# A change to a kernel

A Trainium2 kernel in raw Bass. Each change is traced through the code before it is run; then its result is given, and at the end why.

## The inputs

From the reference program:

~~~python
kernel_name = 'mk_prb_d1_jaxref_r8_5cb91b'
~~~

The reference program's inputs, by name, type and shape:

~~~text
L0_attn_x: float32 [16, 256, 128]
L0_attn_Wq: float32 [128, 128]
L0_attn_bq: float32 [128]
L0_attn_Wk: float32 [128, 128]
L0_attn_bk: float32 [128]
L0_attn_Wv: float32 [128, 128]
L0_attn_bv: float32 [128]
L0_attn_Wo: float32 [128, 128]
L0_attn_bo: float32 [128]
L0_attn_rel_k: float32 [257, 8]
L0_attn_rel_v: float32 [257, 8]
L0_ffn_W1: float32 [512, 128]
L0_ffn_b1: float32 [512]
L0_ffn_W2: float32 [128, 512]
L0_ffn_b2: float32 [128]
~~~

## The kernel

This version passes the check below. Parts that the changes do not touch are left out, as marked.

~~~python
import math
from contextlib import ExitStack
import numpy as np
import concourse.bass as bass
from concourse import mybir
F32 = mybir.dt.float32
F16 = mybir.dt.float16
BF16 = mybir.dt.bfloat16
U32 = mybir.dt.uint32
ALU = mybir.AluOpType
ACT = mybir.ActivationFunctionType
X_AXIS = mybir.AxisListType.X
B, S, D = 16, 256, 128
H = 16
HD = D // H
M = 128
NREL = 2 * M + 1
FF = 4 * D
P = 128
TOK = B * S
KH = S // P
FT = FF // P
G, HH = 4, 4
PARTS = 3
KR = PARTS * 32
QN = 32
NQB = S // QN
# ... lines 28 to 30 left out
COLS = H * QN
CH = 4
NCH = TOK // (CH * P)
VD = HH * HD
VC = 2 * VD + 1
RC = 2 * HD + 1
# ... lines 37 to 42 left out
NU = 2 * S - P
# ... lines 44 to 46 left out
def wait(eng, sem, value):
    if isinstance(value, int) and value <= 0:
        return
    eng.wait_ge(sem, value)
def layer_kernel(nc, x, wqT, bq, wkT, bk, wvT, bv, woT, bo, rel_kT, rel_v, w1T, b1, w2T, b2, out):
    ctx = ExitStack()
    with ctx:
        def sb(name, shape, dt):
            return ctx.enter_context(nc.sbuf_tensor(name, shape, dt))
        def sem(name):
            return ctx.enter_context(nc.semaphore(name))
# ... lines 58 to 60 left out
        y_dram = nc.dram_tensor("y_dram", (P, TOK // P, D), F32, kind="Internal").ap()
        identf = sb("identf", [P, P], F32)
        identb = sb("identb", [P, P], BF16)
        negid = sb("negid", [P, P], BF16)
# ... lines 65 to 69 left out
        qrel = sb("qrel", [KR, H, J, 8 * Q0], F16)
# ... lines 71 to 73 left out
        gv = sb("gv", [P, NU, RC], F16)
# ... lines 75 to 92 left out
        xT = carve([2, CH * P])
# ... lines 94 to 100 left out
        gvraw = attT[:, :, :].rearrange("p b s -> p (b s)")[:, 0:NU * HD].rearrange("p (u d) -> p u d", d=HD)
# ... lines 102 to 108 left out
        wqkv = in_xr(3 * D).rearrange("p (w n) -> p w n", w=3)
        bvb, bobb, bo2b, onesf = in_xr(D), in_xr(D), in_xr(D), in_xr(P)
        w16 = in_xr(2 * FF, F16).rearrange("p (w n) -> p w n", w=2)
        hf = in_xr(2 * CH * P).rearrange("p (s n) -> p s n", s=2)
# ... lines 113 to 115 left out
        bcol = sb("bcol", [P, 2 + FT], F32)
# ... lines 117 to 126 left out
        shift = sb("shift", [P, 2, CH], F32)
        neghalf = sb("neghalf", [P, 2 * CH], F32)
# ... lines 129 to 132 left out
        obd = sb("obd", [P, 2, G, HH, HD], F32)
        obd_flat = obd[:, :, :, :, :].rearrange("p s g h d -> p (s g h d)")
        stats = obd_flat[:, 0:2 * CH * 6].rearrange("p (s t n) -> p s t n", s=2, t=CH)
        mv = obd_flat[:, 2 * CH * 6:2 * CH * 9].rearrange("p (s t n) -> p s t n", s=2, t=CH)
        obd2 = sb("obd2", [P, 2, 2, G, HH, HD], F16)
        obd3 = sb("obd3", [P, 4, G, HH, HD], F16)
        rrden = sb("rrden", [P, QH], F32)
        rsum = sb("rsum", [P, QH, HD], F32)
        ps_s = ctx.enter_context(nc.psum_tensor("ps_s", [P, 2, KH, COLS], F32))
        ps_t = ctx.enter_context(nc.psum_tensor("ps_t", [P, 512], F32))
        ps_o = ctx.enter_context(nc.psum_tensor("ps_o", [P, 512], F32))
        ps_r = ctx.enter_context(nc.psum_tensor("ps_r", [P, 512], F32))
        ps_y = ctx.enter_context(nc.psum_tensor("ps_y", [P, 512], F32))
        q_out = [sem(f"q_out{i}") for i in range(BG)]
        nat_out = [sem(f"nat_out{i}") for i in range(2)]
# ... lines 148 to 154 stand in the diff
    return t.rearrange("s (h d) (a n c) -> s a h d n c", d=HD, a=BG, n=NQB)[1 if s == 2 else 0, bg]
def load_rel_queries(eng, v, qb, bg):
    for s in range(PARTS):
        src = query_source(v["qr_dram"], s, bg)
        for k in range(4):
            rows = slice(32 * s + HD * k, 32 * s + HD * k + HD)
            own = src.rearrange("h d n c -> d h n c")[:, :, bass.ds(qb, 1), 64 * k:64 * k + 64][:, :, 0, :]
            eng.dma_start(v["qrel"][rows, :, k, :], own).then_inc(v["qrel_in"], 16)
def load_queries(eng, v, qb, bg):
    for s in range(PARTS):
        src = query_source(v["q_dram"], s, bg)
        for k in range(4):
            rows = slice(32 * s + HD * k, 32 * s + HD * k + HD)
            own = src.rearrange("(g k) d n c -> k d g n c", k=HH)[k, :, :, bass.ds(qb, 1), :][:, :, 0, :]
            eng.dma_start(v["qbd"][rows, bg, :, k, :], own).then_inc(v["q_in"][bg], 16)
def stack_keys(eng, v, i, signal):
    cols = bass.ds(i * (2 * CH * P), 2 * CH * P)
# ... lines 172 to 179 stand in the diff
    for s in range(2):
        dst = v["q_dram"][s].rearrange("p (a n x c) -> a x p n c", a=BG, n=NQB, x=2)[bg, part]
        eng.dma_start(dst, v["q_nat"][i][:, s, :, :, :].rearrange("p n b q -> p n (b q)")).then_inc(v["nat_out"][i % 2], 16)
def save_queries(eng, v, bg, s):
# ... lines 184 to 189 stand in the diff
            for x in range(2):
                ins = nc.tensor.matmul(bank[:, P * t:P * t + P], v["hid"][:, x, f, P * t:P * t + P],
                                       v["w16"][:, 1, P * f:P * f + P], start=(f == 0 and x == 0 and t == 0),
                                       stop=False, skip_group_check=True)
        if hid_used is not None:
            ins.then_inc(hid_used, 1)
def add_bias(nc, v, bank, which):
    return nc.tensor.matmul(bank.rearrange("p (t n) -> p t n", t=CH), v["pick"][0:64, :],
                            v["bhl"][0:64, which, :].rearrange("p (o n) -> p o n", o=1).to_broadcast([64, CH, D]),
                            start=False, stop=True, skip_group_check=True)
def pair_words(v, x, q, n):
    src = v["qrel"][:, :, :, :].rearrange("p h j c -> p (h j c)").bitcast(U32).rearrange("p (m x q) -> p x q m", m=H * J, x=4)
# ... lines 202 to 206 left out
def build_first(nc, v):
# ... lines 208 to 210 left out
    w16, hf, xT16, bhl, pick = v["w16"], v["hf"], v["xT16"], v["bhl"], v["pick"]
    x_sb, xn, xT, hid = v["x_sb"], v["xn"], v["xT"], v["hid"]
    q_hi, q_lo, k_hi, k_lo = v["q_hi"], v["q_lo"], v["k_hi"], v["k_lo"]
    e4, v_sb, gv, gvraw, eraw = v["e4"], v["v_sb"], v["gv"], v["gvraw"], v["eraw"]
    wqkv, bvb, bobb, bo2b, onesf, bcol = v["wqkv"], v["bvb"], v["bobb"], v["bo2b"], v["onesf"], v["bcol"]
    wthr, wneg = v["wthr"], v["wneg"]
    w1_sb, wabs, wdiv, rcol = v["w1_sb"], v["wabs"], v["wdiv"], v["rcol"]
    stats, mv, vare, rstd, shift, neghalf = v["stats"], v["mv"], v["vare"], v["rstd"], v["shift"], v["neghalf"]
# ... lines 219 to 225 stand in the diff
        def sem(name):
            return ctx.enter_context(nc.semaphore(name))
        w_in, b_in, row_in, ff_in, pad_in = sem("w_in"), sem("b_in"), sem("row_in"), sem("ff_in"), sem("pad_in")
        x_in = [sem(f"x_in{i}") for i in range(4)]
        relv_out, gv_in, pads_ready, e_in = sem("relv_out"), sem("gv_in"), sem("pads_ready"), sem("e_in")
        ones_ready, ident_ready, zero_ready = sem("ones_ready"), sem("ident_ready"), sem("zero_ready")
        dve_step, zero_q = sem("dve_step"), sem("zero_q")
        wabs_ready, gamma_ready = sem("wabs_ready"), sem("gamma_ready")
        w1_ready, w2_ready = sem("w1_ready"), sem("w2_ready")
        var_ready, power_ready, rstd_ready, xn_ready = sem("var_ready"), sem("power_ready"), sem("rstd_ready"), sem("xn_ready")
        xnT_ready, xT_ready = sem("xnT_ready"), sem("xT_ready")
        q_ready, k_ready, v_ready = sem("q_ready"), sem("k_ready"), sem("v_ready")
        nat_hi_ready, nat_lo_ready = sem("nat_hi_ready"), sem("nat_lo_ready")
# ... lines 239 to 252 stand in the diff
            return [g for g, members in enumerate(GROUPS) if c in members][0]
        @block.sync
        def _(sp):
            half = TOK // P // 2
            sp.dma_start(x_sb[:, 0:CH, :], x_t[:, 0:CH, :]).then_inc(x_in[0], 16)
            sp.dma_start(wqkv[:, 0, :], v["wqT"]).then_inc(w_in, 16)
            sp.dma_start(x_sb[:, CH:2 * CH, :], x_t[:, CH:2 * CH, :]).then_inc(x_in[1], 16)
            sp.dma_start(wqkv[:, 1, :], v["wkT"]).then_inc(w_in, 16)
            sp.dma_start(wqkv[:, 2, :], v["wvT"]).then_inc(w_in, 16)
            sp.dma_start(bcol[:, 0:1], v["bq"].rearrange("(p o) -> p o", o=1)).then_inc(b_in, 16)
            sp.dma_start(bcol[:, 1:2], v["bk"].rearrange("(p o) -> p o", o=1)).then_inc(b_in, 16)
            with nc.allow_non_contiguous_dma(reason="512 bias values"):
                sp.dma_start(bcol[:, 2:2 + FT], v["b1"].rearrange("(t p) -> p t", p=P)).then_inc(b_in, 16)
            for t, src in ((bvb, "bv"), (bobb, "bo"), (bo2b, "b2")):
                sp.dma_start(t, v[src].rearrange("(o d) -> o d", o=1).to_broadcast([P, D])).then_inc(row_in, 16)
            sp.dma_start(x_sb[:, 2 * CH:half, :], x_t[:, 2 * CH:half, :]).then_inc(x_in[2], 16)
            sp.dma_start(x_sb[:, half:, :], x_t[:, half:, :]).then_inc(x_in[3], 16)
            sp.dma_start(relv_dram[0:PAD, :], v["rel_v"][0:1, :].to_broadcast([PAD, HD])).then_inc(relv_out, 16)
            sp.dma_start(relv_dram[PAD:PAD + NREL, :], v["rel_v"][:, :]).then_inc(relv_out, 16)
            sp.dma_start(relv_dram[PAD + NREL:2 * S, :],
                         v["rel_v"][NREL - 1:NREL, :].to_broadcast([2 * S - PAD - NREL, HD])).then_inc(relv_out, 16)
            sp.wait_ge(relv_out, 48)
            win = bass.AP(tensor=relv_dram.tensor, offset=0, ap=[[HD, P], [1, NU * HD]])
            sp.dma_start(gvraw.rearrange("p u d -> p (u d)"), win).then_inc(gv_in, 16)
            sp.wait_ge(pads_ready, 2)
            for s in range(PARTS):
                for j in range(J):
                    r0, c0 = 32 * s + HD * j, PAD - (J - 1) + j
                    sp.dma_start(eraw[r0:r0 + HD, c0:c0 + NREL], v["rel_kT"]).then_inc(e_in, 16)
# ... lines 282 to 285 left out
            def keys(i):
                sp.wait_ge(klo_ready, 2 * i + 2)
# ... lines 288 to 294 stand in the diff
            queries(1)
            for s, ready in enumerate((qhi_ready, qlo_ready)):
                sp.wait_ge(ready, NCH // 2)
# ... lines 298 to 300 left out
            sp.wait_ge(zero_q, 2)
# ... lines 302 to 309 left out
            sp.wait_ge(qhi_ready, NCH)
            save_queries(sp, v, 1, 0)
        @block.scalar
        def _(act):
            act.dma_start(w1_sb[:, 0, :], v["w1T"]).then_inc(ff_in, 16)
            act.dma_start(w1_sb[:, 1, :].rearrange("p (t n) -> p t n", t=FT),
                          v["w2T"].rearrange("(t p) n -> p t n", p=P)).then_inc(ff_in, 16)
            with nc.allow_non_contiguous_dma(reason="end rows of rel_k"):
                for end in range(2):
                    src = bass.AP(tensor=v["rel_kT"].tensor, offset=end * (NREL - 1), ap=[[0, KR // HD], [NREL, HD], [1, 1]])
                    act.dma_start(rcol[:, end:end + 1], src).then_inc(pad_in, 16)
            def copy_xT(c):
                act.wait_ge(xnT_ready, c + 1)
                wait(act, v_ready, c - 1)
                nc.scalar.activation(xT[:, c % 2, :], ps_t[:, :], ACT.Copy).then_inc(xT_ready, 1)
# ... lines 325 to 332 stand in the diff
            def query_high(c):
                act.wait_ge(q_ready, c + 1)
# ... lines 335 to 341 left out
                nc.scalar.activation(q_nat[c // 2][:, 0, :, 2 * (c % 2):2 * (c % 2) + 2, :], natural(ps_o[:, :]),
                                     ACT.Identity, bias=bcol[:, 0:1]).then_inc(nat_hi_ready, 1)
            def normalize(c):
                act.wait_ge(rstd_ready, group_of(c) + 1)
                wait(act, xnT_ready, c - 1)
                for t in range(CH):
# ... lines 348 to 353 stand in the diff
            act.wait_ge(b_in, 48)
            for c in range(NCH):
                if c < NCH - 1:
# ... lines 357 to 361 left out
                for f in range(FT):
                    hidden(c, f)
                act.wait_ge(k_ready, c + 1)
                nc.scalar.activation(k_hi[:, tiles(c, CH * P)], ps_r[:, :], ACT.Identity,
                                     bias=bcol[:, 1:2]).then_inc(khi_ready, 1)
                if c < NCH - 1:
                    copy_xT(c + 1)
# ... lines 369 to 378 stand in the diff
        def _(pool):
            nc.gpsimd.memset(identf[:, :], 0.0).then_inc(zero_ready, 1)
# ... lines 381 to 383 left out
            nc.gpsimd.affine_select(out=identf[:, :], in_=identf[:, :], compare_op=ALU.not_equal, fill=1.0, base=0,
                                    pattern=[[-1, P]], channel_multiplier=1).then_inc(ident_ready, 1)
            pool.wait_ge(ones_ready, 2)
            def inverse_deviation(g):
                members = GROUPS[g]
                pool.wait_ge(var_ready, g + 1)
                own = slice(members[0] % 2, members[0] % 2 + len(members))
                nc.gpsimd.tensor_tensor(rstd[:, own, :].rearrange("p a t -> p (a t)"),
                                        vare[:, own, :].rearrange("p a t -> p (a t)"),
                                        neghalf[:, 0:CH * len(members)], ALU.pow).then_inc(power_ready, 1)
                pool.wait_ge(power_ready, g + 1)
                nc.gpsimd.tensor_tensor(shift[:, own, :].rearrange("p a t -> p (a t)"),
                                        mv[:, own, :, :].rearrange("p a t n -> p (a t) n")[:, :, 0],
                                        rstd[:, own, :].rearrange("p a t -> p (a t)"), ALU.mult).then_inc(rstd_ready, 1)
            def residues(part, s, c):
                pool.wait_ge((nat_hi_ready, nat_lo_ready)[s], c + 1)
                own = part.rearrange("p (n j x q y) -> p n j x q y", n=NQB, j=J, x=B // 2, y=2)[:, :, :, c, :, :]
                for b in range(2):
                    ins = nc.gpsimd.tensor_copy(own[:, :, :, :, b],
                                                q_nat[c // 2][:, s, :, 2 * (c % 2) + b, :].rearrange("p n (q j) -> p n j q", j=J))
                return ins
            def hidden_low(c, f):
# ... lines 406 to 414 stand in the diff
                hidden_low(c, 0)
                hidden_low(c, 1)
                if c % 2 == 0 and c + 2 < NCH:
# ... lines 418 to 421 left out
                if c == E_CHUNK:
                    pool.wait_ge(qlo_ready, c + 1)
# ... lines 424 to 433 stand in the diff
                    for part in range(2):
                        half_pair(nc, v, 0, part)
        @block.vector
        def _(dve):
# ... lines 438 to 442 left out
            def sums(c):
                for t in range(CH):
                    last = nc.vector.bn_stats(stats[:, c % 2, t, :], x_sb[:, c * CH + t, :])
                return last
            def variance(g, last):
                step(last)
                own = slice(GROUPS[g][0] % 2, GROUPS[g][0] % 2 + len(GROUPS[g]))
                st, m = (t[:, own, :, :].rearrange("p a t n -> p (a t) n") for t in (stats, mv))
                nc.vector.tensor_tensor(m[:, :, 0], st[:, :, 1], st[:, :, 4], ALU.add)
                nc.vector.tensor_tensor(m[:, :, 1], st[:, :, 1], st[:, :, 4], ALU.subtract)
                step(nc.vector.tensor_tensor(m[:, :, 2], st[:, :, 2], st[:, :, 5], ALU.add))
                nc.vector.tensor_scalar(m[:, :, 0], m[:, :, 0], -0.5, None, ALU.mult)
                nc.vector.tensor_scalar(m[:, :, 2], m[:, :, 2], 1.0 / D, LN_EPS, ALU.mult, ALU.add)
                step(nc.vector.tensor_tensor(m[:, :, 1], m[:, :, 1], m[:, :, 1], ALU.mult))
                nc.vector.scalar_tensor_tensor(out=vare[:, own, :].rearrange("p a t -> p (a t)"), in0=m[:, :, 1], scalar=0.25,
                                               in1=m[:, :, 2], op0=ALU.mult, op1=ALU.add).then_inc(var_ready, 1)
            def low_input(c):
                dve.wait_ge(xhi_ready, c + 1)
                nc.vector.tensor_tensor(xT16[:, c % 2, 1, :], ps_t[:, :], xT16[:, c % 2, 0, :], ALU.subtract).then_inc(xlo_ready, 1)
            def query_low(c):
                dve.wait_ge(nat_hi_ready, c + 1)
                for b in range(2):
                    hi, lo = (q_nat[c // 2][:, s, :, 2 * (c % 2) + b, :] for s in range(2))
                    ins = nc.vector.scalar_tensor_tensor(
                        out=lo, in0=ps_o[:, S * b:S * b + S].rearrange("p (n q) -> p n q", q=QN),
                        scalar=bcol[:, 0:1], in1=hi, op0=ALU.add, op1=ALU.subtract)
                ins.then_inc(nat_lo_ready, 1)
            def add_hidden(c):
                dve.wait_ge(f_ready, c + 1)
                nc.vector.tensor_tensor(x_sb[:, tiles(c), :], ps_f.rearrange("p (t n) -> p t n", t=CH),
# ... lines 473 to 478 stand in the diff
                dve.wait_ge(khi_ready, c + 1)
                nc.vector.scalar_tensor_tensor(
                    out=k_lo[:, tiles(c, CH * P)], in0=ps_r[:, :], scalar=bcol[:, 1:2],
                    in1=k_hi[:, tiles(c, CH * P)], op0=ALU.add, op1=ALU.subtract).then_inc(klo_ready, 1)
            def values(c):
                dve.wait_ge(v_ready, c + 1)
                v4 = ps_y[:, :].rearrange("p (t g e) -> p t g e", t=CH, g=G)
                v_hi = v_sb[:, tiles(c), :, 0:VD]
                nc.vector.tensor_copy(v_hi, v4).then_inc(v_copied, 1)
                dve.wait_ge(v_copied, 2 * c + 1)
                nc.vector.tensor_tensor(v_sb[:, tiles(c), :, VD + 1:VC], v4, v_hi, ALU.subtract).then_inc(v_copied, 1)
            step(nc.vector.memset(hmask[:, :], 0.0))
            for h in range(HH):
                nc.vector.memset(hmask[32 * h:32 * h + 32, h:h + 1], 1.0)
# ... lines 493 to 500 stand in the diff
            variance(0, sums(0))
            dve.wait_ge(ff_in, 32)
            for w in range(2):
                last = nc.vector.tensor_reduce(wabs[:, w:w + 1], w1_sb[:, w, :], X_AXIS, ALU.add,
# ... lines 505 to 509 left out
            step(nc.vector.tensor_scalar(wdiv[:, :], ps_f[:, 0:2], 1.0 / (FF * D), Q_EPS, ALU.mult, ALU.add))
            step(nc.vector.tensor_scalar(wthr[:, 0:2], wdiv[:, :], 0.5, None, ALU.mult))
            step(nc.vector.tensor_scalar(wthr[:, 2:4], wdiv[:, :], -0.5, None, ALU.mult))
            def ternary(w, signal):
                step(nc.vector.tensor_scalar(wneg[:, w, :], w1_sb[:, w, :], wthr[:, 2 + w:3 + w], None, ALU.is_lt))
                nc.vector.scalar_tensor_tensor(out=w16[:, w, :], in0=w1_sb[:, w, :], scalar=wthr[:, w:w + 1],
                                               in1=wneg[:, w, :], op0=ALU.is_gt, op1=ALU.subtract).then_inc(signal, 1)
# ... lines 517 to 525 left out
            nc.vector.tensor_tensor(bhl[32:64, 0, :], bo2b[32:64, :], bhl[32:64, 0, :], ALU.subtract)
            nc.vector.tensor_tensor(bhl[32:64, 1, :], bvb[32:64, :], bhl[32:64, 1, :], ALU.subtract).then_inc(bias_ready, 1)
            dve.wait_ge(b_in, 48)
            def next_sums(c):
# ... lines 530 to 534 left out
                if c + 3 < NCH:
# ... lines 536 to 538 left out
            for c in range(NCH):
                if c > 0:
                    next_sums(c)
# ... lines 542 to 547 stand in the diff
                    hidden_low(c, f)
# ... lines 549 to 555 stand in the diff
                    mid = PAD + M
                    nc.vector.tensor_copy(eraw[:, 0:mid], rcol[:, 0:1].to_broadcast([KR, mid])).then_inc(pads_ready, 1)
                    nc.vector.tensor_copy(eraw[:, mid:], rcol[:, 1:2].to_broadcast([KR, EW - mid])).then_inc(pads_ready, 1)
        @block.tensor
        def _(pe):
            def transpose(c):
                pe.wait_ge(xn_ready, c + 1)
                wait(pe, xlo_ready, c)
                for t in range(CH):
                    ins = nc.tensor.transpose(ps_t[:, P * t:P * t + P], xn[:, c % 2, t, :], identf[:, :])
# ... lines 566 to 571 stand in the diff
                ins.then_inc(h_ready, 1)
            def down(c, f):
                if f == 0:
# ... lines 575 to 580 stand in the diff
            pe.wait_ge(ident_ready, 1)
            transpose(0)
            pe.wait_ge(w_in, 48)
            for c in range(NCH):
                pe.wait_ge(xT_ready, c + 1)
                wait(pe, nat_lo_ready, c)
                nc.tensor.matmul(ps_o[:, :], wqkv[:, 0, :], xT[:, c % 2, :], start=True, stop=True).then_inc(q_ready, 1)
                if c == 0:
                    pe.wait_ge(w1_ready, 1)
# ... lines 590 to 595 stand in the diff
                        pe.wait_ge(bias_ready, 1)
                    down(c - 1, 0)
                    down(c - 1, 1)
                up(c, 2)
                if c > 0:
                    down(c - 1, 2)
                    down(c - 1, 3)
                    add_bias(nc, v, ps_f, 0).then_inc(f_ready, 1)
                up(c, 3)
                wait(pe, klo_ready, c)
# ... lines 606 to 618 stand in the diff
    s0, p32, rsum = v["s0"], v["p32"], v["rsum"]
    attT, xr, mx, mcol = v["attT"], v["xr"], v["mx"], v["mcol"]
    obd2, obd3 = v["obd2"], v["obd3"]
    rmask, obd, rrden, hmask, sel = v["rmask"], v["obd"], v["rrden"], v["hmask"], v["sel"]
    identb, negid = v["identb"], v["negid"]
    ps_s, ps_o, ps_r, ps_y = v["ps_s"], v["ps_o"], v["ps_r"], v["ps_y"]
# ... lines 625 to 627 left out
    r_ps = ps_r[:, 0:QH * RC].rearrange("p (q e) -> p q e", e=RC)
    y_ps = ps_y[:, 0:8 * QN].rearrange("p (b q) -> p b q", b=8)
    NDMA = PARTS * 4
    HALVES = (((2, 1), (3, 0)), ((3, 1),), (), (), ((0, 0),), ((0, 1),), ((1, 0), (1, 1)), ((2, 0),))
    y_dram, out, identf, ps_t = v["y_dram"], v["out"], v["identf"], v["ps_t"]
# ... lines 633 to 643 left out
    ctx = ExitStack()
    with ctx:
        def sem(name):
# ... lines 647 to 653 stand in the diff
        shifted0, shifted, exp0_ready, hi0_ready = sem("shifted0"), sem("shifted"), sem("exp0_ready"), sem("hi0_ready")
        hi_ready, lo0_ready, lo1_ready = sem("hi_ready"), sem("lo0_ready"), sem("lo1_ready")
        rsum_ready = sem("rsum_ready")
        obd_hi_ready, obd_lo_ready = sem("obd_hi_ready"), sem("obd_lo_ready")
        exp_ready, pv_ready, rden_ready, rmask_ready, obd_ready = sem("exp_ready"), sem("pv_ready"), sem("rden_ready"), sem("rmask_ready"), sem("obd_ready")
        oT_ready, oT_copied = sem("oT_ready"), sem("oT_copied")
        rel_ready, rrden_ready, rel_copied = sem("rel_ready"), sem("rrden_ready"), sem("rel_copied")
        wo_in, d_ready, orel_ready, relT_ready = sem("wo_in"), sem("d_ready"), sem("orel_ready"), sem("relT_ready")
        y_in = [sem(f"y_in{m}") for m in range(len(OUT_PARTS))]
        oT_sum_ready, out_ready, y_sum_ready, y_sum_out = sem("oT_sum_ready"), sem("out_ready"), sem("y_sum_ready"), sem("y_sum_out")
        block = ctx.enter_context(nc.Block())
        def loop(eng, body):
# ... lines 666 to 672 left out
        def _(pool):
            def low_part(qb, k):
                pool.wait_ge(hi_ready, UNITS * qb + k + 1)
                nc.gpsimd.tensor_tensor(probs[:, k // 8, 1, 1, k % 8, :], p32[:, k % 2, 1, :],
                                        probs[:, k // 8, 0, 1, k % 8, :], ALU.subtract).then_inc(lo1_ready, 1)
            def body(qb, last):
                for k in range(UNITS):
                    n = UNITS * qb + k
                    su = qb * BG + k // 8 + (k % 8 >= 4)
                    for x, half in HALVES[k % 8] if 0 < su < NQB * BG else ():
                        pool.wait_ge(qrel_in, (su + 1) * (16 * NDMA))
# ... lines 684 to 689 stand in the diff
                            pool.wait_ge(scores_ready, n + 2)
                        low_part(*unit(qb, k - 1))
            for x in range(1, 4):
                for half in range(2):
                    half_pair(nc, v, x, half)
            loop(pool, body)
# ... lines 696 to 701 stand in the diff
                    su = qb * BG + bg
                    if isinstance(qb, int) and qb == 0:
                        if bg == 0:
                            continue
                        sp.wait_ge(q_out[bg], 32)
                    sp.wait_ge(by_q_ready, 8 * su)
# ... lines 708 to 714 stand in the diff
                        sp.wait_ge(nat_out[1], 64)
                    load_queries(sp, v, qb, bg)
                    if su == 1:
                        stack_keys(sp, v, NCH // 2 - 1, v["kst_last"])
# ... lines 719 to 729 left out
        def _(pe):
            def scores(qb, k):
# ... lines 732 to 735 left out
                if isinstance(qb, int) and qb == 0 and S * k == (NCH - 2) * CH * P:
                    pe.wait_ge(v["kst_last"], 16 * PARTS * G)
                for kh in range(KH):
                    wait(pe, (exp0_ready, exp_ready)[kh], UNITS * qb + k - 1)
# ... lines 740 to 751 left out
            def pv(qb, k):
# ... lines 753 to 756 left out
                wait(pe, obd_ready, n)
                for g in range(G):
                    for kh in range(KH):
                        hi, lo = (probs[:, k // 8, x, kh, k % 8, P * g:P * g + P] for x in range(2))
                        val = v_sb[:, KH * k + kh, g, :]
                        nc.tensor.matmul(o_ps[:, g, :], hi, val[:, :], start=(g == 0 and kh == 0), stop=False,
                                         skip_group_check=True)
                        ins = nc.tensor.matmul(o_ps[:, g, 0:VD + 1], lo, val[:, 0:VD + 1], start=False,
                                               stop=(g == G - 1 and kh == KH - 1), skip_group_check=True)
                ins.then_inc(pv_ready, 1)
            def transposed(qb, k):
                pe.wait_ge(obd_lo_ready, UNITS * qb + k + 1)
                if k % 8 == 0:
                    wait(pe, oT_copied, BG * qb + k // 8)
                parts = (obd2[:, k % 2, 0, :, :, :], obd2[:, k % 2, 1, :, :, :], obd3[:, k % 4, :, :, :])
                for x, part in enumerate(parts):
# ... lines 773 to 775 left out
            def relative(qb, bg, part):
                first, last = sum(REL_PARTS[:part]), sum(REL_PARTS[:part + 1])
                if first % QH == 0:
# ... lines 779 to 784 stand in the diff
                for q in range(first, last):
                    for kh in range(KH):
                        hi, lo = (probs[:, bg, x, kh, :, :].rearrange("p b (h q) -> p (b h) q", q=QN)[:, :, q] for x in range(2))
                        win = gv[:, P * kh + S - 1 - q - QN * qb, :]
                        nc.tensor.matmul(r_ps[:, q % QH, :], hi, win, start=(q % QH == 0 and kh == 0), stop=False,
                                         skip_group_check=True)
                        ins = nc.tensor.matmul(r_ps[:, q % QH, 0:HD + 1], lo, win[:, 0:HD + 1], start=False,
                                               stop=(q % QH == QH - 1 and kh == KH - 1), skip_group_check=True)
# ... lines 793 to 800 left out
            def components_by_query(m):
# ... lines 802 to 804 left out
                for half in range(2):
                    wait(pe, orel_ready, 2 * (m - 1) + half + 1)
# ... lines 807 to 810 left out
            def relative_by_head(m):
                pe.wait_ge(exp_ready, ALL)
                pe.wait_ge(orel_ready, 2 * (m + 1))
                for half in range(2):
                    wait(pe, oT_sum_ready, 2 * (m - 1) + half + 1)
# ... lines 816 to 819 left out
            def project(m):
# ... lines 821 to 823 left out
                for half in range(2):
                    pe.wait_ge(oT_sum_ready, 2 * m + half + 1)
                    wait(pe, y_sum_ready, 2 * (m - 1) + half + 1)
# ... lines 827 to 831 left out
            def body(qb, last):
                for k in range(UNITS):
                    n = UNITS * qb + k
                    pe.wait_ge(max_ready, n + 1)
                    wait(pe, mcol_ready, n)
                    for g in range(G):
                        ins = nc.tensor.transpose(ps_tb[:, g, :], mx[:, P * g:P * g + P], identb[:, :])
                    ins.then_inc(maxT_ready, 1)
                    if k < UNITS - 1:
# ... lines 841 to 849 stand in the diff
                    for kh in range(KH):
                        for g in range(G):
                            ins = nc.tensor.matmul(ps_s[:, k % 2, kh, P * g:P * g + P],
# ... lines 853 to 858 stand in the diff
            pe.wait_ge(v["kst_in"], 16 * PARTS * G * (NCH // 2 - 1))
            scores(0, 0)
# ... lines 861 to 886 left out
        def _(act):
            def copy_oT(qb, bg):
# ... lines 889 to 891 left out
                nc.scalar.activation(attT[:, 8 * bg:8 * bg + 8, bass.ds(qb * QN, QN)], y_ps[:, :, :],
                                     ACT.Copy).then_inc(oT_copied, 1)
            def copy_half(qb, k):
                n = UNITS * qb + k
                act.wait_ge(half_ready, n + 1)
                wait(act, max_ready, n)
                nc.scalar.activation(s0[:, :], ps_s[:, k % 2, 0, :], ACT.Copy).then_inc(half_copied, 1)
            def exponentials(qb, k):
                n = UNITS * qb + k
                act.wait_ge(shifted0, n + 1)
                wait(act, lo0_ready, n - 1)
                nc.scalar.activation(p32[:, k % 2, 0, :], ps_s[:, k % 2, 0, :], ACT.Exp, scale=SCALE).then_inc(exp0_ready, 1)
                act.wait_ge(shifted, n + 1)
                wait(act, lo1_ready, n - 1)
                nc.scalar.activation(p32[:, k % 2, 1, :], ps_s[:, k % 2, 1, :], ACT.Exp, scale=SCALE).then_inc(exp_ready, 1)
            def high_part(qb, k, kh):
                n = UNITS * qb + k
                if kh == 0:
                    act.wait_ge(exp0_ready, n + 1)
                    if k % 8 == 0:
                        wait(act, rel_ready, 2 * (BG * qb + k // 8 - 1))
# ... lines 913 to 918 stand in the diff
                        act.wait_ge(v["kst_last"], 16 * PARTS * G)
                else:
                    act.wait_ge(exp_ready, n + 1)
                nc.scalar.activation(probs[:, k // 8, 0, kh, k % 8, :], p32[:, k % 2, kh, :],
                                     ACT.Copy).then_inc((hi0_ready, hi_ready)[kh], 1)
            def high_outputs(qb, k):
                n = UNITS * qb + k
                act.wait_ge(obd_ready, n + 1)
                wait(act, oT_ready, n - 1)
                nc.scalar.activation(obd2[:, k % 2, 0, :, :, :], obd[:, k % 2, :, :, :], ACT.Copy).then_inc(obd_hi_ready, 1)
# ... lines 929 to 949 left out
            def components_together(m):
                for half in range(2):
                    act.wait_ge(d_ready, 2 * m + half + 1)
                    wait(act, relT_ready, 2 * (m - 1))
                    nc.scalar.activation(orel[:, m % 2, :, :, 4 * half:4 * half + 4],
                                         ps_s[:, 0, half, :].rearrange("p (d b h) -> p b h d", d=4, b=8),
                                         ACT.Copy).then_inc(orel_ready, 1)
# ... lines 957 to 970 left out
        def _(dve):
            def maximum(qb, k):
# ... lines 973 to 975 left out
                nc.vector.tensor_tensor(mx[:, :], s0[:, :], ps_s[:, k % 2, 1, :], ALU.max).then_inc(max_ready, 1)
            def low_part(qb, k):
                dve.wait_ge(hi0_ready, UNITS * qb + k + 1)
                nc.vector.tensor_tensor(probs[:, k // 8, 1, 0, k % 8, :], p32[:, k % 2, 0, :],
                                        probs[:, k // 8, 0, 0, k % 8, :], ALU.subtract).then_inc(lo0_ready, 1)
            def low_outputs(qb, k):
                dve.wait_ge(obd_hi_ready, UNITS * qb + k + 1)
                nc.vector.tensor_tensor(obd2[:, k % 2, 1, :, :, :], obd[:, k % 2, :, :, :], obd2[:, k % 2, 0, :, :, :],
                                        ALU.subtract).then_inc(obd_lo_ready, 1)
# ... lines 985 to 987 left out
            def denominators_by_head(qb, k):
                dve.wait_ge(rden_ready, UNITS * qb + k + 1)
                nc.vector.tensor_tensor(rmask[:, :, :], rden.rearrange("p (g o) -> p g o", o=1).to_broadcast([P, G, HH]),
                                        hmask[:, :].rearrange("p (o h) -> p o h", o=1).to_broadcast([P, G, HH]),
                                        ALU.mult).then_inc(rmask_ready, 1)
            def mask_outputs(qb, k):
                n = UNITS * qb + k
                dve.wait_ge(rmask_ready, n + 1)
                wait(dve, obd_lo_ready, n - 1)
                own = rmask[:, :, :].rearrange("p g (h o) -> p g h o", o=1).to_broadcast([P, G, HH, HD])
                nc.vector.tensor_tensor(obd[:, k % 2, :, :, :], o_ps[:, :, 0:VD].rearrange("p g (h d) -> p g h d", h=HH),
                                        own, ALU.mult)
                wait(dve, oT_ready, n - 3)
                nc.vector.tensor_tensor(obd3[:, k % 4, :, :, :], o_ps[:, :, VD + 1:VC].rearrange("p g (h d) -> p g h d", h=HH),
                                        own, ALU.mult).then_inc(obd_ready, 1)
            def sum_relative(qb, bg, half):
# ... lines 1004 to 1006 left out
                nc.vector.reciprocal(rrden[:, :], r_ps[:, :, HD]).then_inc(rrden_ready, 1)
                pairs = bass.AP(tensor=r_ps.tensor, offset=r_ps.offset,
                                ap=[list(r_ps.ap[0]), [RC, QH], [1, HD], [HD + 1, 2]])
                nc.vector.tensor_reduce(rsum[:, :, :], pairs, X_AXIS, ALU.add).then_inc(rsum_ready, 1)
            def divide_relative(qb, bg, half):
# ... lines 1012 to 1014 left out
                nc.vector.tensor_tensor(xr[:, bg, bass.ds(qb * QN + QH * half, QH), :], rsum[:, :, :],
                                        rrden[:, :].rearrange("p (q o) -> p q o", o=1).to_broadcast([P, QH, HD]),
                                        ALU.mult).then_inc(rel_copied, 1)
# ... lines 1018 to 1023 left out
            def body(qb, last):
                for k in range(UNITS):
                    n = UNITS * qb + k
                    dve.wait_ge(maxT_ready, n + 1)
                    wait(dve, shifted, n - 1)
                    nc.vector.tensor_reduce(mcol[:, k % 2, :], ps_tb, X_AXIS, ALU.max).then_inc(mcol_ready, 1)
                    if unit(qb, k - 5):
                        low_outputs(*unit(qb, k - 5))
# ... lines 1032 to 1038 stand in the diff
                                                v["x_sb"][:, own, :], ALU.add).then_inc(rest_added, 1)
                    if unit(qb, k - 1):
                        low_part(*unit(qb, k - 1))
# ... lines 1042 to 1060 left out
            def sum_terms(m):
                bg, qh = OUT_PARTS[m]
                dve.wait_ge(oT_copied, (BG * NQB // KH, BG * NQB - 1 + bg)[qh])
                for half in range(2):
                    dve.wait_ge(relT_ready, 2 * m + half + 1)
                    wait(dve, out_ready, 2 * (m - 1))
                    b0 = 8 * bg + 4 * half
                    nc.vector.tensor_tensor(oT[:, m % 2, 4 * P * half:4 * P * half + 4 * P].rearrange("p (b q) -> p b q", b=4),
                                            ps_s[:, 1, half, :].rearrange("p (b q) -> p b q", b=4),
                                            attT[:, b0:b0 + 4, P * qh:P * qh + P], ALU.add).then_inc(oT_sum_ready, 1)
            def add_rest(m):
                bg, qh = OUT_PARTS[m]
                dve.wait_ge(y_in[m], 16)
                for half in range(2):
                    dve.wait_ge(out_ready, 2 * m + half + 1)
                    b0 = 8 * bg + 4 * half
                    nc.vector.tensor_tensor(y_v[:, qh, b0:b0 + 4, :], (ps_t, ps_o)[half][:, :].rearrange("p (b n) -> p b n", b=4),
                                            y_v[:, qh, b0:b0 + 4, :], ALU.add).then_inc(y_sum_ready, 1)
# ... lines 1079 to 1119 left out
~~~

## The check

Each version is built for the chip and then run in the instruction-level simulator with its race detector on. The run must end, and the outputs must be finite and agree with the reference within bounds. A version can fail by a data race, a semaphore race, a deadlock, NaN or inf, wrong values, a read of memory that it has not written, or a refusal by the build. The simulator fills memory that was never written with NaN and refuses most reads of bytes that still belong to an earlier tile.

## Change 1, to the kernel above

~~~diff
--- before.py
+++ after.py
@@ -148,7 +148,7 @@
         q_in = [sem(f"q_in{i}") for i in range(BG)]
         qrel_in, by_q_ready = sem("qrel_in"), sem("by_q_ready")
         kst_in, kst_last, y_out, y_last = sem("kst_in"), sem("kst_last"), sem("y_out"), sem("y_last")
-        e_ready = sem("e_ready")
+        e_ready, gv_hi_ready = sem("e_ready"), sem("gv_hi_ready")
         build_first(nc, locals())
         build_main(nc, locals())
 def query_source(t, s, bg):
@@ -172,8 +172,8 @@
     for g in range(G):
         for s, part in enumerate(("k_hi", "k_lo", "k_hi")):
             eng.dma_start(v["kst"][32 * s:32 * s + 32, g, cols], v[part][32 * g:32 * g + 32, cols]).then_inc(signal, 16)
-def save_rest(eng, v, i, signal):
-    own = bass.ds(i * (2 * CH), 2 * CH)
+def save_rest(eng, v, c, n, signal):
+    own = bass.ds(c * CH, n * CH)
     eng.dma_start(v["y_dram"][:, own, :], v["x_sb"][:, own, :]).then_inc(signal, 16)
 def save_natural(eng, v, i):
     bg, part = i // BG, i % BG
@@ -184,6 +184,8 @@
     src = (v["q_hi"], v["q_lo"])[s]
     eng.dma_start(v["qr_dram"][s].rearrange("p (a m c) -> a p m c", a=BG, m=NQB * J)[bg],
                   src.rearrange("p (m a c) -> p m a c", a=BG, m=NQB * J)[:, :, bg, :]).then_inc(v["q_out"][bg], 16)
+def gv_part(j, parts):
+    return slice(NU // parts * j, NU // parts * j + NU // parts)
 def down_part(nc, v, bank, fs, hid_used):
     for f in fs:
         for t in range(CH):
@@ -219,7 +221,7 @@
     identf, identb, negid, sel, hmask = v["identf"], v["identb"], v["negid"], v["sel"], v["hmask"]
     ps_s, ps_t, ps_o, ps_r, ps_y = v["ps_s"], v["ps_t"], v["ps_o"], v["ps_r"], v["ps_y"]
     ps_f = ps_s[:, 1, 1, :]
-    E_CHUNK, GV_CHUNKS, BY_Q_CHUNK = 2, (3, 4, 5), 6
+    E_CHUNK, GV_CHUNKS, BY_Q_CHUNK = 2, (5, 6), 6
     GROUPS = ((0,), (1,), (2, 3), (4, 5), (6, 7))
     ctx = ExitStack()
     with ctx:
@@ -239,14 +241,13 @@
         qhi_ready, khi_ready, qlo_ready, klo_ready = sem("qhi_ready"), sem("khi_ready"), sem("qlo_ready"), sem("klo_ready")
         v_copied, h_ready, hid_used, f_ready, y_ready = sem("v_copied"), sem("h_ready"), sem("hid_used"), sem("f_ready"), sem("y_ready")
         hhi_ready, hlo_ready, xhi_ready, xlo_ready = sem("hhi_ready"), (sem("hlo_ready0"), sem("hlo_ready1")), sem("xhi_ready"), sem("xlo_ready")
-        bias_ready, e_hi_ready, gv_hi_ready = sem("bias_ready"), sem("e_hi_ready"), sem("gv_hi_ready")
+        bias_ready, e_hi_ready, hf_ready = sem("bias_ready"), sem("e_hi_ready"), sem("hf_ready")
+        gv_hi_ready = v["gv_hi_ready"]
         nat_out, q_out, kst_in, y_out = v["nat_out"], v["q_out"], v["kst_in"], v["y_out"]
         block = ctx.enter_context(nc.Block())
         x_t = x.rearrange("b (h p) d -> p (b h) d", p=P)
         def tiles(c, n=CH):
             return slice(c * n, c * n + n)
-        def third(j):
-            return slice(NU // 3 * j, NU // 3 * j + NU // 3)
         def natural(t):
             return t.rearrange("p (b n q) -> p n b q", b=2, q=QN)
         def group_of(c):
@@ -288,7 +289,7 @@
                 stack_keys(sp, v, i, kst_in)
             def rest(i):
                 sp.wait_ge(y_ready, 2 * i + 2)
-                save_rest(sp, v, i, y_out)
+                save_rest(sp, v, 2 * i, 2, y_out)
             queries(0)
             keys(0)
             rest(0)
@@ -325,8 +326,9 @@
                 nc.scalar.activation(xT16[:, c % 2, 0, :], ps_t[:, :], ACT.Copy).then_inc(xhi_ready, 1)
             def hidden(c, f):
                 act.wait_ge(h_ready, c * FT + f + 1)
-                wait(act, hlo_ready[1 - f // 2], FT // 2 * (c + f // 2 - 1) + f % 2 + 1)
-                nc.scalar.activation(hf[:, f % 2, :], ps_s[:, 0, f % 2, :], ACT.Relu, bias=bcol[:, 2 + f:3 + f])
+                if f < FT - 1:
+                    wait(act, hlo_ready[1 - f // 2], FT // 2 * (c + f // 2 - 1) + f % 2 + 1)
+                    nc.scalar.activation(hf[:, f % 2, :], ps_s[:, 0, f % 2, :], ACT.Relu, bias=bcol[:, 2 + f:3 + f])
                 wait(act, hid_used, (c - 1) * FT + f + 1)
                 nc.scalar.activation(hid[:, 0, f, :], ps_s[:, 0, f % 2, :], ACT.Relu,
                                      bias=bcol[:, 2 + f:3 + f]).then_inc(hhi_ready, 1)
@@ -348,6 +350,9 @@
                     last = nc.scalar.activation(xn[:, c % 2, t, :], x_sb[:, c * CH + t, :], ACT.Identity,
                                                 bias=shift[:, c % 2, t:t + 1], scale=rstd[:, c % 2, t:t + 1])
                 last.then_inc(xn_ready, 1)
+            act.wait_ge(ident_ready, 1)
+            nc.scalar.activation(identb[:, :], identf[:, :], ACT.Copy)
+            nc.scalar.activation(negid[:, :], identf[:, :], ACT.Copy, scale=-1.0)
             act.wait_ge(x_in[0], 16)
             normalize(0)
             copy_xT(0)
@@ -369,10 +374,6 @@
                 if c == E_CHUNK:
                     act.wait_ge(e_in, 16 * PARTS * J)
                     nc.scalar.activation(e4[:, :], eraw[:, :], ACT.Copy).then_inc(e_hi_ready, 1)
-                if c in GV_CHUNKS:
-                    j = GV_CHUNKS.index(c)
-                    act.wait_ge(gv_in, 16)
-                    nc.scalar.activation(gv[:, third(j), 0:HD], gvraw[:, third(j), :], ACT.Copy).then_inc(gv_hi_ready, 1)
             act.wait_ge(qlo_ready, NCH)
             save_queries(act, v, 1, 1)
         @block.gpsimd
@@ -406,9 +407,9 @@
                 pool.wait_ge(hhi_ready, c * FT + f + 1)
                 nc.gpsimd.tensor_tensor(hid[:, 1, f, :], hf[:, f % 2, :], hid[:, 0, f, :], ALU.subtract).then_inc(hlo_ready[0], 1)
             nc.gpsimd.memset(v["qbd"][:, :, :, :, :].rearrange("p s g h c -> p (s g h c)").bitcast(F32), 0.0).then_inc(zero_q, 1)
-            nc.gpsimd.memset(v["qrel"][:, :, :, :].rearrange("p h j c -> p (h j c)").bitcast(F32), 0.0).then_inc(zero_q, 1)
             inverse_deviation(0)
             inverse_deviation(1)
+            nc.gpsimd.memset(v["qrel"][:, :, :, :].rearrange("p h j c -> p (h j c)").bitcast(F32), 0.0).then_inc(zero_q, 1)
             for c in range(NCH):
                 if c > 0:
                     residues(q_hi, 0, c).then_inc(qhi_ready, 1)
@@ -424,10 +425,6 @@
                     pool.wait_ge(e_hi_ready, 1)
                     nc.gpsimd.tensor_tensor(e4[32:64, :], eraw[32:64, :], e4[32:64, :], ALU.subtract).then_inc(v["e_ready"], 1)
                     pool.wait_ge(v["e_ready"], 1)
-                if c in GV_CHUNKS:
-                    j = GV_CHUNKS.index(c)
-                    pool.wait_ge(gv_hi_ready, j + 1)
-                    nc.gpsimd.tensor_tensor(gv[:, third(j), HD + 1:RC], gvraw[:, third(j), :], gv[:, third(j), 0:HD], ALU.subtract)
                 if c == BY_Q_CHUNK:
                     pool.wait_ge(v["qrel_in"], 16 * PARTS * 4)
                     pool.wait_ge(nat_out[0], 32)
@@ -473,6 +470,11 @@
                                         x_sb[:, tiles(c), :], ALU.add).then_inc(y_ready, 1)
             def hidden_low(c, f):
                 dve.wait_ge(hhi_ready, c * FT + f + 1)
+                if f == FT - 1:
+                    dve.wait_ge(hlo_ready[0], FT // 2 * (c + 1))
+                    nc.vector.tensor_scalar(hf[:, f % 2, :], ps_s[:, 0, f % 2, :], bcol[:, 2 + f:3 + f], 0.0,
+                                            ALU.add, ALU.max).then_inc(hf_ready, 1)
+                    dve.wait_ge(hf_ready, c + 1)
                 nc.vector.tensor_tensor(hid[:, 1, f, :], hf[:, f % 2, :], hid[:, 0, f, :],
                                         ALU.subtract).then_inc(hlo_ready[1], 1)
             def key_low(c):
@@ -493,8 +495,6 @@
             nc.vector.memset(v_sb[:, :, :, VD:VD + 1], 1.0)
             nc.vector.memset(gv[:, :, HD:HD + 1], 1.0)
             dve.wait_ge(ident_ready, 1)
-            nc.vector.tensor_copy(identb[:, :], identf[:, :])
-            nc.vector.tensor_scalar(negid[:, :], identf[:, :], -1.0, None, ALU.mult)
             with nc.allow_low_precision(reason="sums of one 1"):
                 nc.vector.tensor_reduce(sel[:, :], identf[:, :].rearrange("p (h q) -> p q h", h=HH), X_AXIS, ALU.add)
             dve.wait_ge(x_in[0], 16)
@@ -542,6 +542,8 @@
                 query_low(c)
                 if c == 0:
                     next_sums(c)
+                if c == NCH - 1:
+                    values(c)
                 if c > 0:
                     add_hidden(c - 1)
                 for f in range(FT // 2, FT):
@@ -549,7 +551,12 @@
                 key_low(c)
                 if c < NCH - 1:
                     low_input(c + 1)
-                values(c)
+                if c < NCH - 1:
+                    values(c)
+                if c in GV_CHUNKS:
+                    dve.wait_ge(gv_in, 16)
+                    own = gv_part(GV_CHUNKS.index(c), 2)
+                    nc.vector.tensor_copy(gv[:, own, 0:HD], gvraw[:, own, :]).then_inc(gv_hi_ready, 1)
                 if c == 0:
                     ternary(1, w2_ready)
                     dve.wait_ge(pad_in, 32)
@@ -566,6 +573,8 @@
                 ins.then_inc(xnT_ready, 1)
             def up(c, f):
                 wait(pe, hhi_ready, c * FT + f - 1)
+                if f % 2 == 1:
+                    wait(pe, hf_ready, c)
                 for x in range(2):
                     ins = nc.tensor.matmul(ps_s[:, 0, f % 2, :], w16[:, 0, P * f:P * f + P], xT16[:, c % 2, x, :],
                                            start=(x == 0), stop=(x == 1))
@@ -575,6 +584,14 @@
                     wait(pe, y_ready, c)
                 pe.wait_ge(hlo_ready[f // 2], FT // 2 * c + f % 2 + 1)
                 down_part(nc, v, ps_f, (f,), hid_used)
+            def values(c):
+                wait(pe, v_copied, 2 * c)
+                if c == 0:
+                    pe.wait_ge(bias_ready, 1)
+                for t in range(CH):
+                    nc.tensor.matmul(ps_y[:, P * t:P * t + P], xT[:, c % 2, P * t:P * t + P], wqkv[:, 2, :],
+                                     start=(t == 0), stop=False, skip_group_check=True)
+                add_bias(nc, v, ps_y[:, :], 1).then_inc(v_ready, 1)
             pe.wait_ge(ones_ready, 2)
             pe.wait_ge(wabs_ready, 1)
             nc.tensor.matmul(ps_f[:, 0:2], onesf, wabs[:, :], start=True, stop=True).then_inc(gamma_ready, 1)
@@ -590,6 +607,8 @@
                 pe.wait_ge(xlo_ready, c + 1)
                 up(c, 0)
                 up(c, 1)
+                if c == NCH - 1:
+                    values(c)
                 if c > 0:
                     if c == 1:
                         pe.wait_ge(w2_ready, 1)
@@ -606,13 +625,8 @@
                 nc.tensor.matmul(ps_r[:, :], wqkv[:, 1, :], xT[:, c % 2, :], start=True, stop=True).then_inc(k_ready, 1)
                 if c < NCH - 1:
                     transpose(c + 1)
-                wait(pe, v_copied, 2 * c)
-                if c == 0:
-                    pe.wait_ge(bias_ready, 1)
-                for t in range(CH):
-                    nc.tensor.matmul(ps_y[:, P * t:P * t + P], xT[:, c % 2, P * t:P * t + P], wqkv[:, 2, :],
-                                     start=(t == 0), stop=False, skip_group_check=True)
-                add_bias(nc, v, ps_y[:, :], 1).then_inc(v_ready, 1)
+                if c < NCH - 1:
+                    values(c)
 def build_main(nc, v):
     q_out, nat_out = v["q_out"], v["nat_out"]
     kst, e4, qbd, qrel, qrel_by_q, v_sb, gv, probs = v["kst"], v["e4"], v["qbd"], v["qrel"], v["qrel_by_q"], v["v_sb"], v["gv"], v["probs"]
@@ -647,7 +661,7 @@
             return ctx.enter_context(nc.semaphore(name))
         q_in = v["q_in"]
         qrel_in, by_q_ready = v["qrel_in"], v["by_q_ready"]
-        rest_ready, rest_added = sem("rest_ready"), sem("rest_added")
+        rest_ready, rest_added, gv_ready = sem("rest_ready"), sem("rest_added"), sem("gv_ready")
         half_ready, half_copied = sem("half_ready"), sem("half_copied")
         scores_ready, max_ready, maxT_ready = sem("scores_ready"), sem("max_ready"), sem("maxT_ready")
         mcol_ready = sem("mcol_ready")
@@ -684,6 +698,10 @@
                         pool.wait_ge(scores_ready, 8 * (su - 1) + 2 * x + 2)
                         pool.wait_ge(maxT_ready, n + 1)
                         half_pair(nc, v, x, half)
+                    if qb == 0 and 1 <= k < 5:
+                        own = gv_part(k - 1, 4)
+                        nc.gpsimd.tensor_tensor(gv[:, own, HD + 1:RC], v["gvraw"][:, own, :], gv[:, own, 0:HD],
+                                                ALU.subtract).then_inc(gv_ready, 1)
                     if unit(qb, k - 1):
                         if n + 1 < ALL:
                             pool.wait_ge(half_copied, n + 2)
@@ -696,6 +714,7 @@
             low_part(NQB - 1, UNITS - 1)
         @block.sync
         def _(sp):
+            save_rest(sp, v, NCH - 2, 1, v["y_out"])
             save_natural(sp, v, NCH // 2 - 1)
             def body(qb, last):
                 for bg in range(BG):
@@ -708,7 +727,7 @@
                     load_rel_queries(sp, v, qb, bg)
                     if su == 1:
                         sp.wait_ge(rest_added, 1)
-                        save_rest(sp, v, NCH // 2 - 1, v["y_last"])
+                        save_rest(sp, v, NCH - 1, 1, v["y_last"])
                     wait(sp, scores_ready, 8 * (su - 1))
                     if su == 1:
                         sp.wait_ge(nat_out[0], 64)
@@ -779,6 +798,7 @@
                     wait(pe, rsum_ready, 2 * (BG * qb + bg) + first // QH)
                 if first == 0 and qb == 0 and bg == 0:
                     pe.wait_ge(rest_added, 1)
+                    pe.wait_ge(gv_ready, 4)
                 if first == 0:
                     pe.wait_ge(lo0_ready, UNITS * qb + 8 * bg + 8)
                     pe.wait_ge(lo1_ready, UNITS * qb + 8 * bg + 8)
@@ -841,9 +861,6 @@
                         scores(qb, k + 1)
                     elif not last:
                         scores(qb + 1, 0)
-                    if qb == 0 and k == 0:
-                        down_part(nc, v, ps_r[:, :], range(FT), None)
-                        add_bias(nc, v, ps_r[:, :], 0).then_inc(rest_ready, 1)
                     if unit(qb, k - 3):
                         pv(*unit(qb, k - 3))
                     pe.wait_ge(mcol_ready, n + 1)
@@ -853,6 +870,10 @@
                                                    mcol[:, k % 2, g:g + 1].to_broadcast([P, P]), negid[:, :],
                                                    start=False, stop=(g == G - 1), skip_group_check=True)
                         ins.then_inc((shifted0, shifted)[kh], 1)
+                    if qb == 0 and k < FT:
+                        down_part(nc, v, ps_r[:, :], (k,), None)
+                    if qb == 0 and k == FT - 1:
+                        add_bias(nc, v, ps_r[:, :], 0).then_inc(rest_ready, 1)
                     if unit(qb, k - 5):
                         transposed(*unit(qb, k - 5))
                     relative_step(qb, k)
@@ -913,6 +934,8 @@
                     if qb == 0 and k == 0:
                         act.wait_ge(v["y_out"], 16 * (NCH // 2 - 1))
                     if qb == 0 and k == 4:
+                        act.wait_ge(v["y_out"], 16 * (NCH // 2))
+                    if qb == 0 and k == 6:
                         act.wait_ge(v["y_last"], 16)
                     if qb == 0 and k == 8:
                         act.wait_ge(q_out[1], 32)
@@ -1032,7 +1055,7 @@
                     rel = relative_of(qb, k)
                     if rel:
                         sum_relative(*rel)
-                    if qb == 0 and k == 1:
+                    if qb == 0 and k == FT:
                         dve.wait_ge(rest_ready, 1)
                         own = bass.ds(TOK // P - CH, CH)
                         nc.vector.tensor_tensor(v["x_sb"][:, own, :], ps_r[:, :].rearrange("p (t n) -> p t n", t=CH),
~~~

### Trace

1. The diff in order:
   - `gv_hi_ready` moves to the outer scope.
   - `save_rest` takes a chunk `c` and a length `n`; `gv_part` is new; `GV_CHUNKS` becomes (5, 6); `hf_ready` is new.
   - `rest(i)` calls `save_rest(sp, v, 2 * i, 2, y_out)`.
   - ACT `hidden` no longer writes `hf[1]` for f=3; DVE `hidden_low` writes it from `ps_s[:, 0, 1, :]`. PE `up` waits `hf_ready` for odd f.
   - `identb` and `negid` are made on ACT.
   - The high part of `gv` moves to DVE, and its low part to Pool in the main phase with `gv_ready`.
   - The `qrel` memset moves after two `inverse_deviation` calls.
   - `values(7)` comes earlier on PE and DVE.
   - Main phase: chunk 6 of `x_sb` is saved at once on `y_out`, chunk 7 on `y_last`. `down_part` into `ps_r` is spread over k=0..3, and the DVE add moves to k=4. ACT waits at k=0, 4 and 6.

2. Constants: TOK=4096, CH=4, NCH=8, FT=4, NU=384, HD=8, RC=17. `save_rest(2i, 2)` covers tiles 8i..8i+7, as before. Chunk 6 is tiles 24..27 and chunk 7 is 28..31, so every tile is still saved once.

3. `hf` at f=3. Can DVE overwrite `hf[1]` before Pool has read the f=1 value? DVE waits `hlo_ready[0]` at 2(c+1), which includes Pool's `hidden_low(c, 1)`. Its PSUM read follows `hhi_ready` 4c+4, so ACT has finished reading that bank. The read of `hf` after its write on DVE is held by `dve.wait_ge(hf_ready, c + 1)`, which the Trainium skill (the VectorE page) requires, since the drain alone does not make such a read safe.
   - PE's next writer of bank 1 is `up(c+1, 1)`, which waits `hf_ready` c+1. `up(c, 3)` needs `hhi_ready` 4c+2, which is f=1 done.
   - ACT at (c+1, f=1) waits `hlo_ready[1]` at 2c+2, so DVE has read `hf[1]`. First trip c=0: zero waits are skipped. Last trip c=7: `hf_ready` reaches 8.

4. Does that make a cycle? `up(7, 1)` needs `hf_ready` 7, from DVE chunk 6. DVE chunk 6 needs `add_hidden(5)`, whose `f_ready` comes from PE chunk 6 before `up(6, 3)`. All of these precede PE chunk 7, so no cycle.

5. `values(7)`. PE waits `v_copied` 14, met by DVE `values(6)` in chunk 6. DVE then waits `v_ready` 8 before `add_hidden(6)`. PE sends that after `up(7, 0)` and `up(7, 1)` and before `down(6, 0)`, needing `hhi_ready` 27 and 28, `hf_ready` 7 and `xlo_ready` 8, among others that DVE and ACT post by the end of their chunk 6. No cycle.

6. `identb` and `negid`: ACT waits `ident_ready` 1. Pool issues that on the `affine_select`. The outputs are SBUF bf16, legal for ACT, and their shown readers are in the main phase. `sel` on DVE keeps its own wait.

7. `gv`. DVE at c=5 and 6 writes parts of 192 rows into columns 0..7 after `gv_in` 16. Pool at k=1..4 writes parts of 96 rows into columns 9..16, all 384 rows. PE waits `gv_ready` 4 before the first relative matmul. `gvraw` lies in `attT`; does `copy_oT` overwrite it too soon? The first copy needs all eight units of bg 0, and `transposed(0, 7)` comes at PE body k=12. Pool issues the four parts before `low_part(7)`, which belongs to its body k=8, and the first relative group waits `gv_ready` 4. The exact step of that group is left out. No fault is visible.

8. `qrel` memset: `sp.wait_ge(zero_q, 2)` still covers both memsets. Both are issued by Pool, and `var_ready` 2 comes from DVE without needing `zero_q` in the shown lines.

9. `down_part` in steps: f=0 at k=0 has `start`, f=1..3 accumulate, and `add_bias` at k=3 closes. In `ps_r` no other group opens before the relative group, which waits `rest_added`. DVE adds at k=4 after `rest_ready`. SP then saves chunk 7, and ACT waits `y_last` at k=6. DVE's step 4 does not need ACT's `high_part(6)`, so no cycle. `hid` is now read after `shifted0(0)`, so a shared address with `p32` or with low parts of `probs` would matter; its placement is left out, so this stays open.

10. Does the new wait schedule protect `x_sb`? One (kh, k) block of `probs` is 1 KiB and a chunk of `x_sb` is 2 KiB. The old waits fit an `x_sb` at the start of `probs`: chunks 0..5 fill 0..12 KiB, chunk 6 is kh=1, k=4 and 5, and chunk 7 is kh=1, k=6 and 7. The new waits at k=4 (`y_out` 64) and k=6 (`y_last`) match those addresses.

11. The counts of `y_out`. `build_first` issues `rest(0)`, `rest(1)` and, by the count, `rest(2)`: 48 in all. The main phase now begins on SP with `save_rest(sp, v, NCH - 2, 1, v["y_out"])`, adding 16. ACT still has `act.wait_ge(v["y_out"], 16 * (NCH // 2 - 1))`, that is 48, at k=0, and then 64 at k=4. Is the fourth save held until the 48 has been seen?
   - SP's printed line before the save is the opening of its main program. No wait on `y_out` or on an ACT step stands there.
   - The wait for 48 is in ACT's main program, so the two run unordered.
   - The Trainium skill (DMA page) states that the 16 engines post increments separately, that completion is not FIFO per issuing engine, and that two DMAs in flight on one semaphore can let a threshold pass before the earlier one has landed.

12. With numbers: `rest(0)` and `rest(1)` done give 32. `rest(2)` may have posted 10 and the chunk 6 save 6, which makes 48. ACT then writes `probs` over bytes of chunks 0..5 that a save may still be reading. Before the change, 48 was the whole total of `y_out`, and the later save had its own `y_last`.

13. Could an earlier wait settle it? A block boundary orders engine programs, but the Trainium skill does not say that it waits for DMAs. ACT waiting for `y_out` in the main phase indicates the saves may still be open. A wait by SP on `y_out` 48 could only stand in left-out lines 302 to 309.

14. Weighing: steps 3 to 8 close or show no fault, and the `hid` placement in step 9 is open. Step 11 is a visible fault: a wait at 48 which different DMA increments on `y_out` can meet, reached at ACT's first `high_part`. The forecast is a semaphore race on `y_out`.

Verdict before the run: it fails with a semaphore race (chance of passing: 17 in 100).

### Result

The version failed with a semaphore race.

~~~text
SemaphoreRace: Activation (I-13545) waits for semaphore $110 y_out >= 48, which can be met by SP (I-171) (incremented it to 48) and also by SP (I-2397) (incremented it to 64): on hardware the wait may pass after either.
~~~

## Trying a fix

Step 11 found this: Activation's wait for y_out >= 48 counts the third rest save, SP I-171, while the chunk 6 save, SP I-2397 with total 64, is ordered after neither. The chunk 6 save needs its own semaphore; waiting on SP would also serve, but would hold the save back.

~~~diff
--- before.py
+++ after.py
@@ -149,4 +149,5 @@
         qrel_in, by_q_ready = sem("qrel_in"), sem("by_q_ready")
         kst_in, kst_last, y_out, y_last = sem("kst_in"), sem("kst_last"), sem("y_out"), sem("y_last")
+        y_mid = sem("y_mid")
         e_ready, gv_hi_ready = sem("e_ready"), sem("gv_hi_ready")
         build_first(nc, locals())
@@ -715,5 +716,5 @@
         @block.sync
         def _(sp):
-            save_rest(sp, v, NCH - 2, 1, v["y_out"])
+            save_rest(sp, v, NCH - 2, 1, v["y_mid"])
             save_natural(sp, v, NCH // 2 - 1)
             def body(qb, last):
@@ -935,5 +936,5 @@
                         act.wait_ge(v["y_out"], 16 * (NCH // 2 - 1))
                     if qb == 0 and k == 4:
-                        act.wait_ge(v["y_out"], 16 * (NCH // 2))
+                        act.wait_ge(v["y_mid"], 16)
                     if qb == 0 and k == 6:
                         act.wait_ge(v["y_last"], 16)
~~~

With the patch, y_out ends at 48 as before the change, and y_mid has one DMA adding 16, which ACT awaits at k=4 before it writes over chunk 6. No wait cycle arises, since that save waits for nothing in the main phase. The cost is one more semaphore. The main risk is a fault that the first one hid: the placement of hid, read through k=3, or a left-out wait which counted on y_out reaching 64. Chance of passing: 80 in 100.

The patched version passed the check.

The pass confirms that `y_mid` cures the fault: 48 is again the whole total of `y_out`, and the wait at k=4 covers the chunk 6 save alone. The early save and the spread `down_part` remain, so nothing of the change is given up beyond one semaphore. The patched version was not run on a chip, and no run tested the `hid`, `gv` or `values` hunks alone.

## Why change 1 failed

Where DMAs raise the semaphore, as here, a wait for at least a count that the waiting engine does not already know to be reached is safe from an increment that it did not count only when that increment is ordered after the wait, or after the increments that the wait counted. The message applies this rule; the DMA page of the Trainium skill gives the hardware reason. Before the change the wait at k=0 asked for the whole total of `y_out`, and the later save signalled `y_last`.

On a chip, ACT could likely overwrite bytes of `x_sb` that a save still reads; this is not run, and the placement of `x_sb` is not printed.

The trace in hindsight. The forecast was right, and step 11 decided it. Step 7 left the exact step of the first relative group open, step 9 the placement of `hid`, and step 10 inferred the place of `x_sb` from the waits; all rested on left-out lines. Step 13 left open an SP wait on `y_out` in left-out lines; the result shows that nothing there gave the fourth save the order it needed. The patched version passes with the `hid`, `gv` and `values` hunks unchanged, so those doubts close as far as the check goes. The example of 10 and 6 increments in step 12 is not run.

To carry over. When a DMA is added to a semaphore and a wait on it then asks for less than its new total, check that the new DMA is ordered after that wait, or after the increments that the wait counts, or give it its own semaphore.
